# A change to a kernel

A Trainium2 kernel in raw Bass. Each change is traced through the code before it is run; then its result is given, and at the end why.

## The inputs

From the reference program:

~~~python
kernel_name = 'mk_adj_resnorm_d4_adj_r2_1aa055'
~~~

The reference program's inputs, by name, type and shape:

~~~text
x: float32 [8, 1024, 128]
adj: float32 [8, 1024, 1024]
nodemask: float32 [8, 1024]
L0_gnn_Wq: float32 [128, 128]
L0_gnn_Wk: float32 [128, 128]
L0_gnn_Wv: float32 [128, 128]
L0_gnn_Wo: float32 [128, 128]
L0_gnn_bo: float32 [128]
L1_gnn_W_w: float32 [128, 128]
L1_gnn_W_b: float32 [128]
L1_gnn_a_w: float32 [256]
L1_gnn_a_b: float32 [1]
L2_gnn_W: float32 [128, 128]
L2_gnn_bW: float32 [128]
L2_gnn_wai: float32 [1, 128]
L2_gnn_bai: float32 [1]
L2_gnn_waj: float32 [1, 128]
L2_gnn_baj: float32 [1]
L3_gnn_W: float32 [128, 128]
L3_gnn_b: float32 [128]
~~~

## The kernel

This version passes the check below.

~~~python
from contextlib import ExitStack
import concourse.bass as bass
from concourse import mybir
F32 = mybir.dt.float32
BF16 = mybir.dt.bfloat16
ACT = mybir.ActivationFunctionType
ALU = mybir.AluOpType
AX = mybir.AxisListType
P = 128
BANK = 512
HEADS = 8
HD = 16
HG = 4
HP = 2
SLOT = 32
NPROD = 6
Q_PART = (0, 0, 1, 1, 0, 2)
K_PART = (0, 1, 0, 1, 2, 0)
MROW = NPROD * HD
STK = MROW + 2
RING = 8
POOL_KT = (0, 2, 3, 5, 7)
LAG = 3
BIG = 9.0e15
SINK = -1.0e9
LN_EPS = 1e-5
ADJ_EPS = 1e-6
DEG_EPS = 1e-8
SLOPE = 0.2
DVE_LINKS = 151
def gnn_stack_kernel(nc, x, adj, nodemask, Wq, Wk, Wv, Wo, bo, W1, b1, a1w, a1b,
                     W2, b2, wai, bai, waj, baj, W3, b3, out):
    B, N, D = x.shape
    NT = N // P
    QH = N // BANK
    GRP = (HEADS // HG) * QH
    QT = BANK // P
    UN = NT * (HG // HP)
    assert D == P and N == 1024 and HEADS * HD == D
    DVE_KT = tuple(k for k in range(NT) if k not in POOL_KT)
    nD, nP = len(DVE_KT) * (HG // HP), len(POOL_KT) * (HG // HP)
    MAXB = HG * QT * (N // BANK)
    x_v = x.rearrange("b (t p) d -> b p t d", p=P)
    out_v = out.rearrange("b (t p) d -> b p t d", p=P)
    adj_v = adj.rearrange("b (t p) m -> b t p m", p=P)
    qk_dram = nc.dram_tensor("qk_parts", [2, P, 3, N], BF16, kind="Internal").ap()
    with ExitStack() as ctx:
        def sb(name, shape, dt=F32):
            return ctx.enter_context(nc.sbuf_tensor(name, shape, dt))
        def psum(name, shape):
            return ctx.enter_context(nc.psum_tensor(name, shape, F32))
        def sem(name):
            return ctx.enter_context(nc.semaphore(name))
        psS = psum("psS", [P, 2, 2, BANK])
        psO = psum("psO", [P, BANK])
        psX = psum("psX", [P, 2, BANK])
        psM = psum("psM", [P, BANK])
        psS_t = [psS[:, i].rearrange("p a (t c) -> p (a t) c", c=P) for i in range(2)]
        psS_f = [psS[:, i].rearrange("p a c -> p (a c)") for i in range(2)]
        psX_t = psX[:, :, :].rearrange("p a (t c) -> p (a t) c", c=P)
        psX_f = psX[:, :, :].rearrange("p a c -> p (a c)")
        mm_bank = [psX[:, 0], psX[:, 1], psO[:, :], psM[:, :]]
        a_nat = sb("a_nat", [P, NT, N])
        a_t = sb("a_t", [P, NT, N])
        a_te = sb("a_te", [P, len(POOL_KT), N])
        pen = sb("pen", [P, NT, N], BF16)
        qs = sb("qs", [STK, HEADS, N], BF16)
        ks = sb("ks", [STK, HEADS, N], BF16)
        ring = sb("ring", [P, RING, 2 * BANK])
        x_in = sb("x_in", [P, NT, D])
        xc = sb("xc", [P, NT, D])
        y = sb("y", [P, NT, D])
        x_t = sb("x_t", [P, N])
        vaug = sb("vaug", [P, NT, HEADS, SLOT])
        g = sb("g", [P, NT, D + 2])
        o_t = sb("o_t", [P, BANK])
        ident = sb("ident", [P, P])
        identb = sb("identb", [P, P], BF16)
        w_t = sb("w_t", [P, 7, D])
        u12 = sb("u12", [P, 2, 2])
        vrow = sb("vrow", [6, D])
        vcol = sb("vcol", [P, 6])
        brow = sb("brow", [1, 4, D + 2])
        bias = sb("bias", [P, 4, D + 2])
        mask_r = sb("mask_r", [B * NT, P])
        mask = sb("mask", [P, B * NT])
        ones = sb("ones", [1, P])
        rmax = sb("rmax", [P, HG, QT, 2])
        mrow = sb("mrow", [P, HG * QT])
        mpart = sb("mpart", [P, HG * QT, 2], BF16)
        rden = sb("rden", [P, QT, HG])
        st = sb("st", [P, NT, 6])
        mv = sb("mv", [P, NT, 2])
        var = sb("var", [P, NT])
        rstd = sb("rstd", [P, NT])
        mhalf = sb("mhalf", [P, NT])
        ext = sb("ext", [P, NT, 2])
        eexp = sb("eexp", [P, NT, 2])
        deg = sb("deg", [P, NT])
        dis = sb("dis", [P, NT])
        cm = sb("cm", [P, NT])
        sm = sb("sm", [P, 8, NT])
        w12 = sb("w12", [P, 2, NT])
        w_raw = ring[:, 0:1, 0:7 * D].rearrange("p a (w d) -> p (a w) d", d=D)
        on = ring[:, 0, :].rearrange("p (t c) -> p t c", c=D)
        on_t = ring[:, 1, :]
        qkp = [ring[:, 2 + 2 * i:4 + 2 * i, :].bitcast(BF16).rearrange("p a n -> p (a n)")[:, 0:3 * N]
               .rearrange("p (k n) -> p k n", n=N) for i in range(2)]
        res = [ring[:, 6 + i, :] for i in range(2)]
        S = {n: sem(n) for n in (
            "d_w d_small d_xin d_parts d_stack d_out c_const c_wt_ps c_wt c_v_ps c_v c_u_ps c_u c_mask_ps c_row c_bias_ps c_bias "
            "xt_ps xt qk_ps v_ps z1 resid z2 z3 v_sb at_ps at pen ate mx_ps mx mpart mrow_ps mrow "
            "s_ps p_exp p_dve p_pool pv ot ott_ps on ont_ps ont wo xcur var rstd h_ps ext expf g mm1 mm1_free "
            "z_ps ajrow_ps ajcol w12 wrow_ps t2 t e2 p2 mm2 es h3_ps deg dis mm3 mm3_free acc_free "
            "dve act pool").split()}
        d_a = [sem(f"d_a{t}") for t in range(NT)]
        block = ctx.enter_context(nc.Block())
        @block.sync
        def _(sp):
            for w, src in enumerate((Wq, Wk, Wv, Wo, W1, W2, W3)):
                sp.dma_start(w_raw[:, w, :], src).then_inc(S["d_w"], 16)
            sp.dma_start(vrow[0:2, :], a1w.rearrange("(k e) -> k e", k=2)).then_inc(S["d_small"], 16)
            sp.dma_start(vrow[2:3, :], wai).then_inc(S["d_small"], 16)
            sp.dma_start(vrow[3:4, :], waj).then_inc(S["d_small"], 16)
            for i, v in enumerate((b1, b2)):
                sp.dma_start(vrow[4 + i:5 + i, :], v.rearrange("(k e) -> k e", k=1)).then_inc(S["d_small"], 16)
            for i, v in enumerate((bo, b1, b2, b3)):
                sp.dma_start(brow[:, i, 0:D], v.rearrange("(k e) -> k e", k=1)).then_inc(S["d_small"], 16)
            for i, (row, col, v) in enumerate(((1, D, a1b), (2, D, bai), (2, D + 1, baj))):
                sp.dma_start(brow[:, row, col:col + 1], v.rearrange("(k e) -> k e", k=1)).then_inc(S["d_small"], 16)
            sp.dma_start(mask_r[:, :], nodemask.rearrange("b (t p) -> (b t) p", p=P)).then_inc(S["d_small"], 16)
            with sp.Fori(0, B) as b:
                sp.wait_ge(S["xcur"], b * 4)
                sp.dma_start(x_in[:, :, :], x_v[b]).then_inc(S["d_xin"], 16)
                for t in range(NT):
                    if t == 0:
                        sp.wait_ge(S["at"], b * NT)
                        sp.wait_ge(S["pen"], b * NT)
                    sp.dma_start(a_nat[:, t, :], adj_v[b, t]).then_inc(d_a[t], 16)
                for i in range(2):
                    sp.wait_ge(S["z3"], b * 2 + i + 1)
                    sp.dma_start(qk_dram[i], qkp[i]).then_inc(S["d_parts"], 16)
                for i, (stack, part) in enumerate(((qs, Q_PART), (ks, K_PART))):
                    sp.wait_ge(S["d_parts"], b * 32 + 16 * 2)
                    for j in range(NPROD):
                        src = qk_dram[i, :, part[j], :].rearrange("(h r) n -> r h n", r=HD)
                        sp.dma_start(stack[HD * j:HD * (j + 1), :, :], src).then_inc(S["d_stack"], 16)
                sp.wait_ge(S["xcur"], b * 4 + 4)
                sp.dma_start(out_v[b], xc[:, :, :]).then_inc(S["d_out"], 16)
            sp.wait_ge(S["d_out"], B * 16)
        @block.gpsimd
        def _(pool):
            nc.gpsimd.memset(ident[:, :], 0.0).then_inc(S["pool"], 1)
            nc.gpsimd.memset(mhalf[:, :], -0.5).then_inc(S["pool"], 1)
            nc.gpsimd.memset(vaug[:, :, :, :], 0.0).then_inc(S["pool"], 1)
            pool.wait_ge(S["pool"], 3)
            nc.gpsimd.affine_select(out=ident[:, :], in_=ident[:, :], compare_op=ALU.not_equal, fill=1.0,
                                    base=0, pattern=[[-1, P]], channel_multiplier=1).then_inc(S["pool"], 1)
            nc.gpsimd.memset(vaug[:, :, :, HD:HD + 1], 1.0).then_inc(S["c_const"], 1)
            pool.wait_ge(S["pool"], 4)
            nc.gpsimd.tensor_copy(identb[:, :], ident[:, :]).then_inc(S["c_const"], 1)
            POOLK = 4
            with pool.Fori(0, B) as b:
                def inv_sqrt(layer):
                    pool.wait_ge(S["var"], b * 4 + layer + 1)
                    nc.gpsimd.tensor_tensor(rstd[:, :], var[:, :], mhalf[:, :], ALU.pow).then_inc(S["rstd"], 1)
                pool.wait_ge(S["ate"], b + 1)
                for i in range(GRP):
                    qh = i % QH
                    for n, kt in enumerate(POOL_KT):
                        for pr in range(HG // HP):
                            u = i * UN + kt * (HG // HP) + pr
                            tile = ring[:, u % RING, :].rearrange("p (h q) -> p h q", h=HP)
                            e = a_te[:, n, qh * BANK:(qh + 1) * BANK].unsqueeze(1).to_broadcast([P, HP, BANK])
                            pool.wait_ge(S["p_exp"], b * GRP * UN + u + 1)
                            nc.gpsimd.tensor_tensor(tile, tile, e, ALU.mult).then_inc(S["p_pool"], 1)
                inv_sqrt(0)
                inv_sqrt(1)
                pool.wait_ge(S["deg"], b + 1)
                nc.gpsimd.tensor_tensor(dis[:, :], deg[:, :], mhalf[:, :], ALU.pow).then_inc(S["dis"], 1)
                inv_sqrt(2)
                inv_sqrt(3)
        @block.scalar
        def _(act):
            act.wait_ge(S["c_wt_ps"], 1)
            nc.scalar.copy(w_t[:, :, :], psS[:, :, :, :].rearrange("p i a (t c) -> p (i a t) c", c=D)[:, 0:7, :]).then_inc(S["c_wt"], 1)
            act.wait_ge(S["c_v_ps"], 1)
            nc.scalar.copy(vcol[:, :], psO[:, 0:6]).then_inc(S["c_v"], 1)
            act.wait_ge(S["c_u_ps"], 1)
            nc.scalar.copy(u12[:, :, :], psM[:, 0:4].rearrange("p (l k) -> p l k", l=2)).then_inc(S["c_u"], 1)
            act.wait_ge(S["c_bias_ps"], 1)
            nc.scalar.copy(bias[:, 0:3, :], psX[:, 0, 0:3 * (D + 2)].rearrange("p (l c) -> p l c", l=3)).then_inc(S["c_bias"], 1)
            nc.scalar.copy(bias[:, 3, :], psX[:, 1, 0:D + 2]).then_inc(S["c_bias"], 1)
            act.wait_ge(S["c_mask_ps"], 1)
            nc.scalar.copy(mask[:, :], psO[:, 0:B * NT]).then_inc(S["c_bias"], 1)
            with act.Fori(0, B) as b:
                def xt_copy(layer):
                    act.wait_ge(S["xt_ps"], b * 4 + layer + 1)
                    nc.scalar.copy(x_t[:, :], psS_f[0]).then_inc(S["xt"], 1)
                def part_copies(i, src, scale):
                    act.wait_ge(S["qk_ps"], b * 2 + i + 1)
                    nc.scalar.activation(qkp[i][:, 0, :], src, ACT.Copy, scale=scale).then_inc(S["z1"], 1)
                xt_copy(0)
                part_copies(0, psS_f[1], 1.0 / HD ** 0.5)
                part_copies(1, psX_f, 1.0)
                act.wait_ge(S["v_ps"], b + 1)
                nc.scalar.copy(vaug[:, :, :, 0:HD],
                               psS_t[0].rearrange("p t (h d) -> p t h d", d=HD)).then_inc(S["v_sb"], 1)
                for i in range(2):
                    act.wait_ge(S["resid"], b * 2 + i + 1)
                    nc.scalar.copy(qkp[i][:, 1, :], res[i]).then_inc(S["z2"], 1)
                for t in range(NT):
                    act.wait_ge(S["at_ps"], b * NT + t + 1)
                    nc.scalar.copy(a_t[:, :, t * P:(t + 1) * P], psS_t[(t + 1) % 2]).then_inc(S["at"], 1)
                def max_rows(i):
                    gi, qh = i // QH, i % QH
                    act.wait_ge(S["mrow_ps"], b * GRP + i + 1)
                    for j in range(HG):
                        last = nc.scalar.copy(qs[MROW:STK, HG * gi + j, qh * BANK:(qh + 1) * BANK],
                                              psM[SLOT * j:SLOT * j + 2, :])
                    last.then_inc(S["mrow"], 1)
                max_rows(0)
                for i in range(GRP):
                    for s in range(UN):
                        u = i * UN + s
                        act.wait_ge(S["s_ps"], b * GRP * UN + u + 1)
                        if u >= RING:
                            act.wait_ge(S["pv"], b * GRP * NT + (u - RING) // (HG // HP) + 1)
                        nc.scalar.activation(ring[:, u % RING, :], psS_f[u % 2], ACT.Exp).then_inc(S["p_exp"], 1)
                        if s == 2 * LAG + 1 and i > 0:
                            act.wait_ge(S["pv"], b * GRP * NT + i * NT)
                            nc.scalar.copy(o_t[:, :], psO[:, :]).then_inc(S["ot"], 1)
                    if i + 1 < GRP:
                        max_rows(i + 1)
                act.wait_ge(S["pv"], b * GRP * NT + GRP * NT)
                nc.scalar.copy(o_t[:, :], psO[:, :]).then_inc(S["ot"], 1)
                act.wait_ge(S["ont_ps"], b + 1)
                nc.scalar.copy(on_t, psS_f[0]).then_inc(S["ont"], 1)
                xt_copy(1)
                act.wait_ge(S["ext"], b + 1)
                nc.scalar.activation(eexp[:, :, :], ext[:, :, :], ACT.Exp).then_inc(S["expf"], 1)
                xt_copy(2)
                act.wait_ge(S["w12"], b + 1)
                nc.scalar.activation(sm[:, 6, :], sm[:, 5, :], ACT.Exp).then_inc(S["es"], 1)
                act.wait_ge(S["wrow_ps"], b + 1)
                for k in range(NT + 1):
                    if k < NT:
                        nc.scalar.activation(ring[:, k, :], psS_f[1], ACT.Identity,
                                             bias=sm[:, 7, k:k + 1]).then_inc(S["t2"], 1)
                    if k > 0:
                        act.wait_ge(S["t"], b * NT + k)
                        nc.scalar.activation(ring[:, k - 1, :], ring[:, k - 1, :], ACT.Exp).then_inc(S["e2"], 1)
                xt_copy(3)
        @block.vector
        def _(dve):
            nc.vector.memset(ones[:, :], 1.0).then_inc(S["c_const"], 1)
            nc.vector.memset(ks[MROW:STK, :, :], 1.0).then_inc(S["c_const"], 1)
            dve.wait_ge(S["c_u"], 1)
            dve.wait_ge(S["d_small"], 16 * 13)
            nc.vector.tensor_tensor(brow[:, 1, D:D + 1], brow[:, 1, D:D + 1], psM[0:1, 8:9], ALU.add).then_inc(S["c_row"], 1)
            nc.vector.tensor_copy(brow[:, 1, D + 1:D + 2], psM[0:1, 9:10]).then_inc(S["c_row"], 1)
            nc.vector.tensor_tensor(brow[:, 2, D:D + 2], brow[:, 2, D:D + 2], psM[0:1, 10:12], ALU.add).then_inc(S["c_row"], 1)
            nc.vector.memset(brow[:, 0, D:D + 2], 0.0).then_inc(S["c_row"], 1)
            nc.vector.memset(brow[:, 3, D:D + 2], 0.0).then_inc(S["c_row"], 1)
            nc.vector.memset(g[:, :, D:D + 2], 1.0).then_inc(S["dve"], 1)
            dve.wait_ge(S["dve"], 1)
            with dve.Fori(0, B) as b:
                chain = [0]
                def link(ins, tile=None):
                    chain[0] += 1
                    ins.then_inc(S["dve"], 1)
                    if tile is not None and tile >= 0:
                        aggregate(tile)
                    dve.wait_ge(S["dve"], b * DVE_LINKS + chain[0] + 1)
                def spread(cols, width=D):
                    return cols.unsqueeze(2).to_broadcast([P, cols.shape[1], width])
                def statistics(t):
                    link(nc.vector.bn_stats(st[:, t, :], y[:, t, :]))
                def aggregate(t):
                    nc.vector.bn_aggr(mv[:, t, :], st[:, t, :]).then_inc(S["dve"], 1)
                    chain[0] += 1
                def normalise(layer):
                    nc.vector.memset(rmax[:, 0, 0, 0:1], 0.0)
                    for t in range(0 if layer == 0 else NT - 1, NT):
                        aggregate(t)
                    dve.wait_ge(S["dve"], b * DVE_LINKS + chain[0] + 1)
                    nc.vector.tensor_scalar(var[:, :], mv[:, :, 1], LN_EPS, None, ALU.add).then_inc(S["var"], 1)
                    dve.wait_ge(S["rstd"], b * 4 + layer + 1)
                    if layer == 0:
                        dve.wait_ge(S["d_out"], b * 16)
                    for t in range(NT):
                        last = nc.vector.tensor_scalar(xc[:, t, :], y[:, t, :], mv[:, t, 0:1], rstd[:, t:t + 1],
                                                       ALU.subtract, ALU.mult)
                    last.then_inc(S["xcur"], 1)
                    dve.wait_ge(S["xcur"], b * 4 + layer + 1)
                for i, (src, scale) in enumerate(((psS_f[1], 1.0 / HD ** 0.5), (psX_f, 1.0))):
                    dve.wait_ge(S["z1"], b * 2 + i + 1)
                    nc.vector.scalar_tensor_tensor(res[i], src, scale, qkp[i][:, 0, :],
                                                   ALU.mult, ALU.subtract).then_inc(S["resid"], 1)
                for i in range(2):
                    dve.wait_ge(S["z2"], b * 2 + i + 1)
                    nc.vector.tensor_tensor(qkp[i][:, 2, :], res[i], qkp[i][:, 1, :], ALU.subtract).then_inc(S["z3"], 1)
                for t in range(NT):
                    dve.wait_ge(d_a[t], b * 16 + 16)
                    nc.vector.tensor_scalar(pen[:, t, :], a_nat[:, t, :], 0.0, -BIG, ALU.is_le, ALU.mult).then_inc(S["pen"], 1)
                dve.wait_ge(S["at"], b * NT + NT)
                for n, kt in enumerate(POOL_KT):
                    last = nc.vector.tensor_scalar(a_te[:, n, :], a_t[:, kt, :], ADJ_EPS, None, ALU.add)
                last.then_inc(S["ate"], 1)
                def max_bank(i, m):
                    dve.wait_ge(S["mx_ps"], b * GRP * MAXB + i * MAXB + m + 1)
                    j, qt, kh = m // (2 * QT), m // 2 % QT, m % 2
                    nc.vector.reduce_max(rmax[:, j, qt, kh:kh + 1], psX[:, m % 2, :], AX.X).then_inc(S["mx"], 1)
                def max_parts(i):
                    dve.wait_ge(S["mx"], b * GRP * MAXB + (i + 1) * MAXB)
                    r = rmax[:, :, :, :].rearrange("p j t k -> p (j t) k")
                    link(nc.vector.tensor_tensor(mrow[:, :], r[:, :, 0], r[:, :, 1], ALU.max))
                    link(nc.vector.tensor_scalar(mpart[:, :, 0], mrow[:, :], -1.0, None, ALU.mult))
                    nc.vector.scalar_tensor_tensor(mpart[:, :, 1], mrow[:, :], -1.0, mpart[:, :, 0],
                                                   ALU.mult, ALU.subtract).then_inc(S["mpart"], 1)
                def attention_out(i):
                    gi, qh = i // QH, i % QH
                    dve.wait_ge(S["ott_ps"], b * GRP + i + 1)
                    v = psM[:, :].rearrange("p (t j c) -> p t j c", t=QT, j=HG)
                    link(nc.vector.reciprocal(rden[:, :, :], v[:, :, :, HD]))
                    o = y[:, qh * QT:(qh + 1) * QT, gi * HG * HD:(gi + 1) * HG * HD].rearrange("p t (j d) -> p t j d", d=HD)
                    nc.vector.tensor_tensor(o, v[:, :, :, 0:HD], rden[:, :, :].unsqueeze(3).to_broadcast([P, QT, HG, HD]),
                                            ALU.mult).then_inc(S["on"], 1)
                for m in range(MAXB):
                    max_bank(0, m)
                max_parts(0)
                for i in range(GRP):
                    qh = i % QH
                    m = 0
                    for s in range(UN):
                        kt = s // (HG // HP)
                        u = i * UN + s
                        for _ in range(3):
                            if i + 1 < GRP and m < MAXB:
                                max_bank(i + 1, m)
                                m += 1
                        if kt in DVE_KT:
                            tile = ring[:, u % RING, :].rearrange("p (h q) -> p h q", h=HP)
                            e = a_t[:, kt, qh * BANK:(qh + 1) * BANK].unsqueeze(1).to_broadcast([P, HP, BANK])
                            dve.wait_ge(S["p_exp"], b * GRP * UN + u + 1)
                            nc.vector.scalar_tensor_tensor(tile, e, ADJ_EPS, tile, ALU.add, ALU.mult).then_inc(S["p_dve"], 1)
                        if s == 9 and i > 0:
                            attention_out(i - 1)
                        if s == 11 and i + 1 < GRP:
                            max_parts(i + 1)
                attention_out(GRP - 1)
                dve.wait_ge(S["wo"], b + 1)
                link(nc.vector.tensor_tensor(y[:, :, :], psS_t[1], x_in[:, :, :], ALU.add))
                link(nc.vector.tensor_tensor(y[:, :, :], y[:, :, :], bias[:, 0:1, 0:D].to_broadcast([P, NT, D]), ALU.add))
                for t in range(NT):
                    statistics(t)
                normalise(0)
                def extras(row):
                    link(nc.vector.tensor_tensor(ext[:, :, :], psM[:, 0:2 * NT].rearrange("p (t k) -> p t k", k=2),
                                                 bias[:, row:row + 1, D:D + 2].to_broadcast([P, NT, 2]), ALU.add))
                def biased(row):
                    link(nc.vector.tensor_tensor(g[:, :, 0:D], psS_t[1],
                                                 bias[:, row:row + 1, 0:D].to_broadcast([P, NT, D]), ALU.add))
                dve.wait_ge(S["h_ps"], b + 1)
                extras(1)
                nc.vector.tensor_copy(sm[:, 0, 0:2], ext[:, 0, :]).then_inc(S["ext"], 1)
                biased(1)
                dve.wait_ge(S["expf"], b + 1)
                nc.vector.tensor_tensor(g[:, :, 0:D], g[:, :, 0:D], spread(eexp[:, :, 1]), ALU.mult)
                nc.vector.tensor_copy(g[:, :, D], eexp[:, :, 1]).then_inc(S["g"], 1)
                for t in range(NT):
                    bank = mm_bank[t % 4]
                    dve.wait_ge(S["mm1"], b * NT + t + 1)
                    link(nc.vector.tensor_tensor(sm[:, 0, t:t + 1], bank[:, D:D + 1], eexp[:, t, 0:1], ALU.mult))
                    link(nc.vector.reciprocal(sm[:, 1, t:t + 1], sm[:, 0, t:t + 1]))
                    link(nc.vector.tensor_tensor(sm[:, 2, t:t + 1], sm[:, 1, t:t + 1], eexp[:, t, 0:1], ALU.mult))
                    nc.vector.tensor_scalar(deg[:, t:t + 1], bank[:, D + 1:D + 2], 1.0, DEG_EPS, ALU.add, ALU.add)
                    if t > 0:
                        aggregate(t - 1)
                    ins = nc.vector.scalar_tensor_tensor(y[:, t, :], bank[:, 0:D], sm[:, 2, t:t + 1], xc[:, t, :], ALU.mult, ALU.add)
                    ins.then_inc(S["mm1_free"], 1)
                    dve.wait_ge(S["mm1_free"], b * NT + t + 1)
                    statistics(t)
                nc.vector.memset(g[:, :, D], 1.0).then_inc(S["deg"], 1)
                normalise(1)
                dve.wait_ge(S["z_ps"], b + 1)
                extras(2)
                nc.vector.tensor_scalar(sm[:, 7, :], ext[:, :, 1], SLOPE, None, ALU.mult).then_inc(S["ajcol"], 1)
                dve.wait_ge(S["ajrow_ps"], b + 1)
                nc.vector.tensor_tensor(g[:, :, 0:D], psS_t[1],
                                        bias[:, 2:3, 0:D].to_broadcast([P, NT, D]), ALU.add).then_inc(S["g"], 1)
                for t in range(NT):
                    ins = nc.vector.tensor_tensor_reduce(out=ring[:, t, :], in0=pen[:, t, :], in1=psX_f, scale=1.0,
                                                         scalar=-3.0e38, op0=ALU.add, op1=ALU.max,
                                                         accum_out=sm[:, 0, t:t + 1])
                link(ins)
                link(nc.vector.tensor_tensor(sm[:, 1, :], sm[:, 0, :], ext[:, :, 0], ALU.add))
                link(nc.vector.scalar_tensor_tensor(sm[:, 2, :], sm[:, 1, :], SLOPE, sm[:, 1, :], ALU.mult, ALU.max))
                link(nc.vector.tensor_scalar(sm[:, 3, :], sm[:, 2, :], SINK, None, ALU.max))
                nc.vector.tensor_tensor(w12[:, 0, :], ext[:, :, 0], sm[:, 3, :], ALU.subtract)
                nc.vector.scalar_tensor_tensor(w12[:, 1, :], ext[:, :, 0], SLOPE, sm[:, 3, :], ALU.mult, ALU.subtract)
                nc.vector.tensor_scalar(sm[:, 5, :], sm[:, 3, :], -1.0, SINK, ALU.mult, ALU.add).then_inc(S["w12"], 1)
                dve.wait_ge(S["wrow_ps"], b + 1)
                for k in range(NT + 1):
                    if k < NT:
                        dve.wait_ge(S["t2"], b * NT + k + 1)
                        nc.vector.scalar_tensor_tensor(ring[:, k, :], psS_f[0], ext[:, k, 1:2], ring[:, k, :],
                                                       ALU.add, ALU.max).then_inc(S["t"], 1)
                    if k > 0:
                        dve.wait_ge(S["e2"], b * NT + k)
                        nc.vector.scalar_tensor_tensor(ring[:, k - 1, :], a_t[:, k - 1, :], 0.0, ring[:, k - 1, :],
                                                       ALU.is_gt, ALU.min).then_inc(S["p2"], 1)
                dve.wait_ge(S["mm2"], b + 1)
                dve.wait_ge(S["es"], b + 1)
                for t in range(NT):
                    acc = mm_bank[t // 3][:, (t % 3) * (D + 1):(t % 3 + 1) * (D + 1)]
                    link(nc.vector.tensor_tensor(sm[:, 0, t:t + 1], acc[:, D:D + 1], sm[:, 6, t:t + 1], ALU.add))
                    link(nc.vector.reciprocal(sm[:, 1, t:t + 1], sm[:, 0, t:t + 1]))
                    link(nc.vector.scalar_tensor_tensor(y[:, t, :], acc[:, 0:D], sm[:, 1, t:t + 1], xc[:, t, :],
                                                        ALU.mult, ALU.add), tile=t - 1)
                    statistics(t)
                normalise(2)
                dve.wait_ge(S["dis"], b + 1)
                mb = mask[:, bass.ts(b, NT)]
                link(nc.vector.tensor_tensor(cm[:, :], dis[:, :], mb, ALU.mult))
                dve.wait_ge(S["h3_ps"], b + 1)
                biased(3)
                nc.vector.tensor_tensor(g[:, :, 0:D], g[:, :, 0:D], spread(dis[:, :]), ALU.mult).then_inc(S["g"], 1)
                dve.wait_ge(S["g"], b * 3 + 3)
                for t in range(NT):
                    bank = mm_bank[t % 4]
                    dve.wait_ge(S["mm3"], b * NT + t + 1)
                    ins = nc.vector.tensor_tensor(y[:, t, :], bank[:, 0:D], g[:, t, 0:D], ALU.add)
                    ins.then_inc(S["mm3_free"], 1)
                    dve.wait_ge(S["mm3_free"], b * NT + t + 1)
                    link(nc.vector.tensor_scalar(y[:, t, :], y[:, t, :], cm[:, t:t + 1], 0.0, ALU.mult, ALU.max))
                    link(nc.vector.tensor_tensor(y[:, t, :], y[:, t, :], xc[:, t, :], ALU.add), tile=t - 1)
                    statistics(t)
                normalise(3)
                assert chain[0] == DVE_LINKS, chain[0]
        @block.tensor
        def _(pe):
            mm = nc.tensor.matmul
            pe.wait_ge(S["c_const"], 4)
            pe.wait_ge(S["d_w"], 16 * 7)
            for w in range(7):
                bank, at = w // 4, w % 4
                last = nc.tensor.transpose(psS[:, bank // 2, bank % 2, at * P:(at + 1) * P], w_raw[:, w, :], ident[:, :])
            last.then_inc(S["c_wt_ps"], 1)
            pe.wait_ge(S["d_small"], 16 * 13)
            nc.tensor.transpose(psO[:, 0:6], vrow[:, :], ident[0:6, 0:6]).then_inc(S["c_v_ps"], 1)
            pe.wait_ge(S["c_v"], 1)
            for l in range(2):
                mm(psM[:, 2 * l:2 * l + 2], w_raw[:, 4 + l, :], vcol[:, 2 * l:2 * l + 2], start=True, stop=True)
                last = mm(psM[0:1, 8 + 2 * l:10 + 2 * l], vcol[:, 4 + l:5 + l], vcol[:, 2 * l:2 * l + 2], start=True, stop=True)
            last.then_inc(S["c_u_ps"], 1)
            nc.tensor.transpose(psO[:, 0:B * NT], mask_r[:, :], ident[0:B * NT, 0:B * NT]).then_inc(S["c_mask_ps"], 1)
            pe.wait_ge(S["c_row"], 5)
            rows = brow[:, :, :].rearrange("p l c -> p (l c)")
            mm(psX[:, 0, 0:3 * (D + 2)], ones[:, :], rows[:, 0:3 * (D + 2)], start=True, stop=True)
            mm(psX[:, 1, 0:D + 2], ones[:, :], rows[:, 3 * (D + 2):4 * (D + 2)], start=True, stop=True).then_inc(S["c_bias_ps"], 1)
            pe.wait_ge(S["c_wt"], 1)
            pe.wait_ge(S["c_bias"], 3)
            with pe.Fori(0, B) as b:
                def transposes(src, dst, done):
                    for t in range(NT):
                        last = nc.tensor.transpose(dst[:, t, :], src[:, t, :], ident[:, :])
                    last.then_inc(done, 1)
                def project(dst, w, done, extra=None):
                    for t in range(NT):
                        xt = x_t[:, t * P:(t + 1) * P]
                        last = mm(dst[:, t, :], xt, w_t[:, w, :], start=True, stop=True)
                        if extra is not None:
                            last = mm(psM[:, 2 * t:2 * t + 2], xt, u12[:, extra, :], start=True, stop=True)
                    last.then_inc(done, 1)
                pe.wait_ge(S["d_xin"], b * 16 + 16)
                transposes(x_in, psS_t[0], S["xt_ps"])
                pe.wait_ge(S["xt"], b * 4 + 1)
                for w, dst in enumerate((psS[:, 1], psX)):
                    for h in range(2):
                        last = mm(dst[:, h, :], w_t[:, w, :], x_t[:, h * BANK:(h + 1) * BANK], start=True, stop=True)
                    last.then_inc(S["qk_ps"], 1)
                project(psS_t[0], 2, S["v_ps"])
                for t in range(NT):
                    pe.wait_ge(d_a[t], b * 16 + 16)
                    if t == 0:
                        pe.wait_ge(S["resid"], b * 2 + 1)
                    elif t == 1:
                        pe.wait_ge(S["v_sb"], b + 1)
                    else:
                        pe.wait_ge(S["at"], b * NT + t - 1)
                    for k in range(NT):
                        last = nc.tensor.transpose(psS_t[(t + 1) % 2][:, k, :], a_nat[:, t, k * P:(k + 1) * P], ident[:, :])
                    last.then_inc(S["at_ps"], 1)
                def max_bank(i, m):
                    gi, qh = i // QH, i % QH
                    j, qt, kh = m // (2 * QT), m // 2 % QT, m % 2
                    h, q0 = HG * gi + j, qh * BANK + qt * P
                    n = i * MAXB + m
                    if n >= 2:
                        pe.wait_ge(S["mx"], b * GRP * MAXB + n - 1)
                    mm(psX[:, m % 2, :], qs[0:MROW, h, q0:q0 + P], ks[0:MROW, h, kh * BANK:(kh + 1) * BANK],
                       start=True, stop=True).then_inc(S["mx_ps"], 1)
                def max_rows(i):
                    pe.wait_ge(S["mpart"], b * GRP + i + 1)
                    if i > 1:
                        pe.wait_ge(S["on"], b * GRP + i - 1)
                    for j in range(HG):
                        for qt in range(QT):
                            last = mm(psM[SLOT * j:SLOT * j + 2, qt * P:(qt + 1) * P], mpart[:, j * QT + qt, :],
                                      identb[:, :], start=(qt == 0), stop=(qt == QT - 1), skip_group_check=True,
                                      tile_position=(0, SLOT * j))
                    last.then_inc(S["mrow_ps"], 1)
                def value_products(v):
                    i, kt = v // NT, v % NT
                    if kt == 0 and i > 0:
                        pe.wait_ge(S["ot"], b * GRP + i)
                    if kt in POOL_KT:
                        pe.wait_ge(S["p_pool"], b * GRP * nP + i * nP + (POOL_KT.index(kt) + 1) * (HG // HP))
                    else:
                        pe.wait_ge(S["p_dve"], b * GRP * nD + i * nD + (DVE_KT.index(kt) + 1) * (HG // HP))
                    for j in range(HG):
                        u = v * (HG // HP) + j // HP
                        last = mm(psO[SLOT * j:SLOT * (j + 1), :], vaug[:, kt, HG * (i // QH) + j, :],
                                  ring[:, u % RING, (j % HP) * BANK:(j % HP + 1) * BANK],
                                  start=(kt == 0), stop=(kt == NT - 1), tile_position=(0, SLOT * j), skip_group_check=True)
                    last.then_inc(S["pv"], 1)
                def output_transposes(i):
                    pe.wait_ge(S["ot"], b * GRP + i + 1)
                    if i + 1 < GRP:
                        pe.wait_ge(S["mrow"], b * GRP + i + 1)
                    for t in range(QT):
                        last = nc.tensor.transpose(psM[:, t * P:(t + 1) * P], o_t[:, t * P:(t + 1) * P], ident[:, :])
                    last.then_inc(S["ott_ps"], 1)
                pe.wait_ge(S["d_stack"], b * 16 * 2 * NPROD + 16 * 2 * NPROD)
                pe.wait_ge(S["resid"], b * 2 + 2)
                for m in range(MAXB):
                    max_bank(0, m)
                pe.wait_ge(S["at"], b * NT + NT)
                max_rows(0)
                for i in range(GRP):
                    gi, qh = i // QH, i % QH
                    pe.wait_ge(S["mrow"], b * GRP + i + 1)
                    m = 0
                    for s in range(UN):
                        u = i * UN + s
                        kt, pr = s // (HG // HP), s % (HG // HP)
                        for _ in range(3):
                            if i + 1 < GRP and m < MAXB:
                                max_bank(i + 1, m)
                                m += 1
                        if u >= 2:
                            pe.wait_ge(S["p_exp"], b * GRP * UN + u - 1)
                        for k in range(HP):
                            h = HG * gi + HP * pr + k
                            last = mm(psS[:, u % 2, k, :], ks[:, h, kt * P:(kt + 1) * P],
                                      qs[:, h, qh * BANK:(qh + 1) * BANK], start=True, stop=True)
                        last.then_inc(S["s_ps"], 1)
                        v = u // (HG // HP) - LAG
                        if pr == 1 and v >= 0:
                            value_products(v)
                        if s == 9 and i > 0:
                            output_transposes(i - 1)
                        if s == 13 and i + 1 < GRP:
                            max_rows(i + 1)
                for v in range(GRP * NT - LAG, GRP * NT):
                    value_products(v)
                output_transposes(GRP - 1)
                pe.wait_ge(S["on"], b * GRP + GRP)
                transposes(y, psS_t[0], S["ont_ps"])
                pe.wait_ge(S["ont"], b + 1)
                for t in range(NT):
                    last = mm(psS_t[1][:, t, :], on_t[:, t * P:(t + 1) * P], w_t[:, 3, :], start=True, stop=True)
                last.then_inc(S["wo"], 1)
                pe.wait_ge(S["xcur"], b * 4 + 1)
                transposes(xc, psS_t[0], S["xt_ps"])
                pe.wait_ge(S["xt"], b * 4 + 2)
                project(psS_t[1], 4, S["h_ps"], extra=0)
                pe.wait_ge(S["g"], b * 3 + 1)
                for t in range(NT):
                    if t >= 4:
                        pe.wait_ge(S["mm1_free"], b * NT + t - 3)
                    for k in range(NT):
                        last = mm(mm_bank[t % 4][:, 0:D + 2], a_t[:, k, t * P:(t + 1) * P], g[:, k, :],
                                  start=(k == 0), stop=(k == NT - 1))
                    last.then_inc(S["mm1"], 1)
                pe.wait_ge(S["xcur"], b * 4 + 2)
                transposes(xc, psS_t[0], S["xt_ps"])
                pe.wait_ge(S["xt"], b * 4 + 3)
                project(psS_t[1], 5, S["z_ps"], extra=1)
                pe.wait_ge(S["ajcol"], b + 1)
                for t in range(NT):
                    last = mm(psX_t[:, t, :], ext[:, t, 1:2].to_broadcast([P, P]), ident[:, :], start=True, stop=True)
                last.then_inc(S["ajrow_ps"], 1)
                pe.wait_ge(S["w12"], b + 1)
                pe.wait_ge(S["g"], b * 3 + 2)
                for k in range(2):
                    for t in range(NT):
                        last = mm(psS_t[k][:, t, :], w12[:, k, t:t + 1].to_broadcast([P, P]), ident[:, :], start=True, stop=True)
                last.then_inc(S["wrow_ps"], 1)
                for k in range(NT):
                    pe.wait_ge(S["p2"], b * NT + k + 1)
                    for t in range(NT):
                        last = mm(mm_bank[t // 3][:, (t % 3) * (D + 1):(t % 3 + 1) * (D + 1)],
                                  ring[:, k, t * P:(t + 1) * P], g[:, k, 0:D + 1],
                                  start=(k == 0 and t % 3 == 0), stop=(k == NT - 1), skip_group_check=True)
                last.then_inc(S["mm2"], 1)
                pe.wait_ge(S["xcur"], b * 4 + 3)
                transposes(xc, psS_t[0], S["xt_ps"])
                pe.wait_ge(S["xt"], b * 4 + 4)
                project(psS_t[1], 6, S["h3_ps"])
                pe.wait_ge(S["g"], b * 3 + 3)
                for t in range(NT):
                    if t >= 4:
                        pe.wait_ge(S["mm3_free"], b * NT + t - 3)
                    for k in range(NT):
                        last = mm(mm_bank[t % 4][:, 0:D], a_t[:, k, t * P:(t + 1) * P], g[:, k, 0:D],
                                  start=(k == 0), stop=(k == NT - 1))
                    last.then_inc(S["mm3"], 1)
_INS = ['x', 'adj', 'nodemask', 'L0_gnn_Wq', 'L0_gnn_Wk', 'L0_gnn_Wv', 'L0_gnn_Wo', 'L0_gnn_bo',
        'L1_gnn_W_w', 'L1_gnn_W_b', 'L1_gnn_a_w', 'L1_gnn_a_b', 'L2_gnn_W', 'L2_gnn_bW', 'L2_gnn_wai',
        'L2_gnn_bai', 'L2_gnn_waj', 'L2_gnn_baj', 'L3_gnn_W', 'L3_gnn_b']
def kernel(**inputs):
    import numpy as _np
    import concourse.bacc as _bacc
    from concourse import mybir as _mybir
    from concourse.bass_utils import run_bass_kernel_spmd as _run
    nc = _bacc.Bacc("TRN2", target_bir_lowering=False, num_devices=1)
    arrays, args = {}, []
    for name in _INS:
        a = _np.ascontiguousarray(inputs[name])
        arrays[f"in_{name}_dram"] = a
        args.append(nc.dram_tensor(f"in_{name}_dram", a.shape, _mybir.dt.from_np(a.dtype), kind="ExternalInput").ap())
    out = nc.dram_tensor("out_0_dram", inputs['x'].shape, _mybir.dt.from_np(_np.dtype('float32')), kind="ExternalOutput").ap()
    gnn_stack_kernel(nc, *args, out)
    r = _run(nc, [arrays], core_ids=[0])
    return r.results[0]["out_0_dram"]
~~~

## The check

Each version is built for the chip and then run in the instruction-level simulator with its race detector on. The run must end, and the outputs must be finite and agree with the reference within bounds. A version can fail by a data race, a semaphore race, a deadlock, NaN or inf, wrong values, a read of memory that it has not written, or a refusal by the build. The simulator fills memory that was never written with NaN and refuses most reads of bytes that still belong to an earlier tile. The race detector takes semaphore waits and drains, with what follows from them, as order. Queue order serves between TensorE's matmuls and transposes, except in the row-tile case below; on another engine it does not order a compute instruction's write after an earlier compute instruction's read, whatever the distance. It also counts as data races, when nothing orders them, two engines on one PSUM bank and 32-partition quadrant, reads included; two matmuls from different row tiles of one tiling mode into one bank and quadrant; and two Pool instructions in which different Q7 cores both read or both write the same 16 partitions, the cores being counted from each operand's start partition. A wait on an engine's compute instruction covers its earlier compute instructions. Most reads of SBUF or PSUM bytes last written under another tensor's name are refused, padding included.

## Change 1, to the kernel above

~~~diff
--- before.py
+++ after.py
@@ -129,25 +129,33 @@
             for i, (row, col, v) in enumerate(((1, D, a1b), (2, D, bai), (2, D + 1, baj))):
                 sp.dma_start(brow[:, row, col:col + 1], v.rearrange("(k e) -> k e", k=1)).then_inc(S["d_small"], 16)
             sp.dma_start(mask_r[:, :], nodemask.rearrange("b (t p) -> (b t) p", p=P)).then_inc(S["d_small"], 16)
-            with sp.Fori(0, B) as b:
-                sp.wait_ge(S["xcur"], b * 4)
-                sp.dma_start(x_in[:, :, :], x_v[b]).then_inc(S["d_xin"], 16)
-                for t in range(NT):
-                    if t == 0:
-                        sp.wait_ge(S["at"], b * NT)
-                        sp.wait_ge(S["pen"], b * NT)
-                    sp.dma_start(a_nat[:, t, :], adj_v[b, t]).then_inc(d_a[t], 16)
+            def load_graph(n):
+                sp.dma_start(x_in[:, :, :], x_v[n]).then_inc(S["d_xin"], 16)
+                for t in range(NT):
+                    sp.dma_start(a_nat[:, t, :], adj_v[n, t]).then_inc(d_a[t], 16)
+            def stack_parts(b):
                 for i in range(2):
                     sp.wait_ge(S["z3"], b * 2 + i + 1)
                     sp.dma_start(qk_dram[i], qkp[i]).then_inc(S["d_parts"], 16)
+                sp.wait_ge(S["d_parts"], b * 32 + 16 * 2)
                 for i, (stack, part) in enumerate(((qs, Q_PART), (ks, K_PART))):
-                    sp.wait_ge(S["d_parts"], b * 32 + 16 * 2)
                     for j in range(NPROD):
                         src = qk_dram[i, :, part[j], :].rearrange("(h r) n -> r h n", r=HD)
                         sp.dma_start(stack[HD * j:HD * (j + 1), :, :], src).then_inc(S["d_stack"], 16)
+            def store_graph(b):
                 sp.wait_ge(S["xcur"], b * 4 + 4)
                 sp.dma_start(out_v[b], xc[:, :, :]).then_inc(S["d_out"], 16)
-            sp.wait_ge(S["d_out"], B * 16)
+            load_graph(0)
+            with sp.Fori(0, B - 1) as b:
+                stack_parts(b)
+                sp.wait_ge(S["at"], b * NT + NT)
+                sp.wait_ge(S["pen"], b * NT + NT)
+                sp.wait_ge(S["xcur"], b * 4 + 1)
+                load_graph(b + 1)
+                store_graph(b)
+            stack_parts(B - 1)
+            store_graph(B - 1)
+            sp.wait_ge(S["d_out"], B * 16 + 16)
         @block.gpsimd
         def _(pool):
             nc.gpsimd.memset(ident[:, :], 0.0).then_inc(S["pool"], 1)
@@ -254,6 +262,7 @@
         @block.vector
         def _(dve):
             nc.vector.memset(ones[:, :], 1.0).then_inc(S["c_const"], 1)
+            nc.vector.memset(xc[:, :, :], 0.0).then_inc(S["d_out"], 16)
             nc.vector.memset(ks[MROW:STK, :, :], 1.0).then_inc(S["c_const"], 1)
             dve.wait_ge(S["c_u"], 1)
             dve.wait_ge(S["d_small"], 16 * 13)
@@ -287,7 +296,7 @@
                     nc.vector.tensor_scalar(var[:, :], mv[:, :, 1], LN_EPS, None, ALU.add).then_inc(S["var"], 1)
                     dve.wait_ge(S["rstd"], b * 4 + layer + 1)
                     if layer == 0:
-                        dve.wait_ge(S["d_out"], b * 16)
+                        dve.wait_ge(S["d_out"], b * 16 + 16)
                     for t in range(NT):
                         last = nc.vector.tensor_scalar(xc[:, t, :], y[:, t, :], mv[:, t, 0:1], rstd[:, t:t + 1],
                                                        ALU.subtract, ALU.mult)
@@ -617,6 +626,7 @@
                         last = mm(mm_bank[t % 4][:, 0:D], a_t[:, k, t * P:(t + 1) * P], g[:, k, 0:D],
                                   start=(k == 0), stop=(k == NT - 1))
                     last.then_inc(S["mm3"], 1)
+                pe.wait_ge(S["mm3_free"], b * NT + NT)
 _INS = ['x', 'adj', 'nodemask', 'L0_gnn_Wq', 'L0_gnn_Wk', 'L0_gnn_Wv', 'L0_gnn_Wo', 'L0_gnn_bo',
         'L1_gnn_W_w', 'L1_gnn_W_b', 'L1_gnn_a_w', 'L1_gnn_a_b', 'L2_gnn_W', 'L2_gnn_bW', 'L2_gnn_wai',
         'L2_gnn_bai', 'L2_gnn_waj', 'L2_gnn_baj', 'L3_gnn_W', 'L3_gnn_b']
~~~

### Trace

1. Hunks in order.
- SP stream: the loop splits into `load_graph`, `stack_parts` and `store_graph`. Graph 0 is loaded ahead, graph b+1 is loaded inside trip b, and the loop runs B-1 trips with the last graph peeled. It touches, among others, `x_in`, `a_nat`, `xc`, `qkp`, `qk_dram`, `qs`, `ks`, `d_xin`, `d_a`, `d_parts`, `d_stack` and `d_out`. The final wait grows by 16.
- Vector preamble: a memset of `xc` adds 16 to `d_out`.
- `normalise(0)`: the wait becomes `b * 16 + 16`.
- Tensor loop end: `pe.wait_ge(S["mm3_free"], b * NT + NT)` is new.

2. Is `x_in` overwritten while still read? Its readers are `transposes(x_in, ...)` on PE and the DVE add of `x_in` after `wo`. SP waits `xcur >= 4b+1` before loading graph b+1. For b=0 that is 1, set by the last `xc` write of `normalise(0)`, after the add, which `link` has waited on. The PE transposes precede through `xt_ps`, `xt`, `qk_ps` and onward. Both readers are closed by `sp.wait_ge(S["xcur"], b * 4 + 1)`.

3. Is `a_nat` safe? PE reads tile t and ACT then increments `at`; DVE reads it for `pen`. For b=0 SP waits `at >= 8` and `pen >= 8`, and for a middle b it waits 8b+8. The eighth `at` follows the eighth `at_ps`, so all 64 transposes are done. The eighth `pen` covers all DVE reads. No later line reads `a_nat`.

4. Load semaphores. PE and DVE wait `d_a[t] >= 16b+16`. The increments to 16b+32 come from a load issued only after `at` and `pen` of graph b, which follow those waits. `d_xin` is likewise passed before `xcur` reaches 4b+1. No second transfer on one of these semaphores is in flight with a pending wait. The full multiple of 16 is awaited, as the Trainium skill's DMA page demands.

5. Stack DMAs. `z3` of graph b+1 descends from `qk_ps` of b+1, which PE posts after all matmuls of b that read `qs` and `ks`. PE also waited for `d_stack` at 192b+192, so the earlier reads of `qk_dram` are complete. Moving the `d_parts` wait before the outer loop loses nothing: the value 32b+32 is the same for both stacks.

6. The early load removes an order: formerly `x_in` of b+1 waited for `xcur >= 4(b+1)`, so PE could not start b+1 before DVE ended b. What can PE touch now? It first waits `mm3_free >= 8b+8`. DVE reads the mm3 banks in `tensor_tensor(y[:, t, :], bank[:, 0:D], ...)` and the eighth increment follows the reads of `psX` banks 0 and 1, `psO` and `psM`. So `mm(dst[:, h, :] ...)` into `psX` finds no DVE reader.

7. `psS_t[0]` is rewritten by the x transposes of b+1. Its last reader is ACT `xt_copy(3)`, and PE waited `xt >= 4b+4`. `psS[:, 1]` is rewritten by the Q projection; its last reader is `biased(3)` on DVE, before `g` 3b+3 and before `mm3_free`. Both bank sets are free of other engines.

8. ACT in b+1 writes `x_t`, `qkp` and `vaug`. `x_t` was read by `project(..., 6)`, earlier on PE than the new `xt_ps`. `qkp` lies in ring slots 2 to 5, last read by mm2 on PE and last written by DVE in the `p2` lines; `qk_ps` follows both. `vaug` was read by `value_products`, long past. ACT writes to `a_t` wait on `at_ps` of b+1, after mm3 reads; the DVE reads of `a_t` in `p2` come before `mm3_free`.

9. DVE tail of b against the early engines: `normalise(3)` uses `rmax`, `y`, `st`, `mv`, `var`, `rstd` and `xc`. None of the early PE or ACT lines touches them. Pool's `inv_sqrt(3)` writes `rstd`; its next loop trip waits on `ate`.

10. `xc` against the store. For b=0 DVE waits `d_out >= 16`, met by the memset alone, because store 0 follows `xcur >= 4`. For b=1 it waits 32, memset plus store 0; store 1 is issued only after `xcur >= 8`. The last graph waits 16B. The end wait is 16B+16, and the sum is 16 plus 16B. Each value has one possible set of increments, and the memset's increment is ordered before the first DMA's.

11. Is the increment itself legal? The Trainium skill's overview says that DMA semaphores increment by 16 and compute semaphores by 1, and the DMA page asks for a dedicated semaphore that is 0 at first DMA use. `nc.vector.memset(xc[:, :, :], 0.0).then_inc(S["d_out"], 16)` departs from both: a compute instruction adds 16, and the first store starts with the value at 16. The arithmetic of step 10 holds regardless. Whether the builder enforces either rule is not shown in the printed lines; this remains an open risk of refusal rather than an established fault.

12. The memset's other effects: `xc` is fp32 in SBUF, a legal operand. PE's `c_const >= 4` still counts two DVE and two Pool increments. The memset write and the first `normalise(0)` writes are ordered by the `d_out` wait.

13. Deadlock? SP in trip b needs `z3`, `at`, `pen`, `xcur` 4b+1 and `xcur` 4b+4 of graph b, and `d_parts` from its own transfers. Those need loads of b (issued earlier) and `d_out` 16b+16, whose stores through b-1 were issued in previous trips. The peeled part needs the same for B-1, whose load went out in trip B-2. `mm3_free` 8b+8 needs only DVE after mm3 of the same graph. No cycle forms.

14. Indices: `load_graph(b + 1)` reaches B-1 at trip B-2; `x_v`, `adj_v` and `out_v` stay in bounds. No new tensor is allocated.

15. Weighing: every data order that the old `xcur` wait gave is replaced. The riskiest new access is PE writing `psX` for b+1 while DVE could still read mm3 output; `pe.wait_ge(S["mm3_free"], b * NT + NT)` closes it. The remaining doubt is the 16-step increment by a Vector instruction on a DMA semaphore, a refusal if enforced. The forecast is a pass.

Verdict before the run: it passes the check (chance of passing: 69 in 100).

### Result

The version passed the check.

## Why change 1 passed

A near version failed with a data race:

~~~text
PsumBankConflict: PSUM bank conflict (core 0): PE WRITE(psX) and the earlier DVE READ(psX) both use PSUM bank 5, partitions 0-31, and nothing orders them: the earlier instruction is DVE instruction #412 and engine PE is only synchronized with DVE instructions through #407.
Prior Instruction I-2261 : DVE TensorTensor wait:S[mm3]>=R[DVE_tmp_1850] out=[dt.float32@y_set+512:[[1024, 128], [1, 128]]] in=[dt.float32@psX_set:[[1024, 128], [1, 128]], dt.float32@g_set+520:[[1040, 128], [1, 128]]] op=AluOpType.add  update:S[mm3_free]++1
[cut]
~~~

From that version to this one:

~~~diff
--- before.py
+++ after.py
@@ -627,4 +627,5 @@
                                   start=(k == 0), stop=(k == NT - 1))
                     last.then_inc(S["mm3"], 1)
+                pe.wait_ge(S["mm3_free"], b * NT + NT)
 _INS = ['x', 'adj', 'nodemask', 'L0_gnn_Wq', 'L0_gnn_Wk', 'L0_gnn_Wv', 'L0_gnn_Wo', 'L0_gnn_bo',
         'L1_gnn_W_w', 'L1_gnn_W_b', 'L1_gnn_a_w', 'L1_gnn_a_b', 'L2_gnn_W', 'L2_gnn_bW', 'L2_gnn_wai',
~~~

The riskiest place is the end of a graph on PE. In the starting kernel, `x_in` of the next graph was loaded only after `sp.wait_ge(S["xcur"], b * 4)`. PE's `d_xin` wait therefore also covered the last DVE reads of the mm3 banks. Change 1 loads it after `xcur` reaches `b * 4 + 1`, so that cover is gone.

The near version lacks only `pe.wait_ge(S["mm3_free"], b * NT + NT)`. Its message names the DVE `TensorTensor` with output `y_set+512` and input `g_set+520`. These are t = 4 (512 / 128 and 520 / 130), which reads `psX[:, 0]`, bank 5. The last wait there, at t = 7, is for `b * NT + 4`, the read of t = 3. Five DVE instructions lie from that read to the next, matching #407 and #412. The write is likely the next graph's K projection into `psX`; the message prints no PE instruction.

With the added line PE waits for all eight reads, covering both `psX` banks, `psO` and `psM`. The deciding rule is that two engines on one PSUM bank and quadrant need an order. The message reports it, and the Trainium skill's PSUM page calls the overlap a hardware error.

The simulator passes this version; a chip is not run.

The trace in hindsight. The forecast was right. Step 6 decided it: it found that the early load removes the order which `xcur` gave, and closed the mm3 banks with the `mm3_free` wait; step 15 ranked the same access as riskiest. The recount agrees: 8 × 8 = 64 transposes, 16 × 2 × 6 = 192 for `d_stack`, and 16 + 16B for `d_out`. Step 11 left open whether a Vector instruction may add 16 to a DMA semaphore. The pass shows that the build and the simulator accept it here. It does not settle the Trainium skill's statement that a DMA semaphore must be 0 at first DMA use; on a chip that is not run.

To carry over. When a load is moved earlier across loop trips, list every PSUM bank that the removed wait also protected, and check that the next trip's first TensorE write waits for the last read of each bank, not just the reads covered by a rotation wait that lags by four tiles.
